# A change to a kernel

A Trainium2 kernel in raw Bass. Each change is traced through the code before it is run; then its result is given, and at the end why.

## The kernel

This version passes the check below. Parts that the changes do not touch are left out, as marked.

~~~python
import numpy as np
import concourse.bass as bass
from concourse import mybir
from contextlib import ExitStack
F32 = mybir.dt.float32
F32R = mybir.dt.float32r
BF16 = mybir.dt.bfloat16
U32 = mybir.dt.uint32
I32 = mybir.dt.int32
ALU = mybir.AluOpType
ACT = mybir.ActivationFunctionType
AX = mybir.AxisListType
P = 128
D = 256
KD = D // P
SEQ = 256
TOKENS = 16 * SEQ
BLK = 512
BS = BLK // SEQ
BT = BLK // P
NB = TOKENS // BLK
# ... lines 22 to 42 left out
    def sb(self, name, shape, dt=F32):
        return self.ctx.enter_context(self.nc.sbuf_tensor(f"{self.phase}_{name}", shape, dt))
    def ps(self, name):
        return self.ctx.enter_context(self.nc.psum_tensor(f"{self.phase}_{name}", [P, 512], F32))
    def sem(self, name):
        self.sems.append(self.nc.alloc_semaphore(name=f"{self.phase}_{name}"))
        return self.sems[-1]
# ... lines 50 to 53 left out
def rwkv_phase(nc, x_t, x_tok, w_rkvo, decay, first_u, mixes, x1):
    with ExitStack() as ctx:
# ... lines 56 to 71 left out
        x_res = s.sb("x_res", [P, BT, D])
        stats = s.sb("stats", [P, BT, 6])
        moments = s.sb("moments", [P, BT, 2])
# ... lines 75 to 84 left out
        res_in = s.sem("res_in")
# ... lines 86 to 94 left out
        projected = [s.sem(f"{q}_projected") for q in ("r", "k", "v")]
# ... lines 96 to 104 left out
        res_added = s.sem("res_added")
# ... lines 106 to 108 left out
        normed = s.sem("normed")
# ... lines 110 to 331 left out
        def _(pe):
# ... lines 333 to 351 left out
            def step_out(blk, c):
# ... lines 353 to 355 left out
                if c == 0 and not (isinstance(blk, int) and blk == 0):
                    pe.wait_ge(res_added, blk)
# ... lines 358 to 381 left out
E = 32
CAP = -(-5 * TOKENS // (4 * E))
CH2 = CAP // 2
SLOTROWS = E * CAP
ROW = D + E + 1
IDCOL = D + E
SUMS = 2
SUMROWS = TOKENS + P
def ffn_phase(nc, ident_dram, wq_gate_up, wq_down, s_gate_up, s_down, empty_rows, slots_dram, sums_dram, x1, x2):
    with ExitStack() as ctx:
# ... lines 392 to 403 left out
        x_res = s.sb("x_res", [P, BT, D])
# ... lines 405 to 408 left out
        y_rows = s.sb("y_rows", [P, BT, D])
        x_out = s.sb("x_out", [P, BT, D])
        stats = s.sb("stats", [P, BT, 6])
        moments = s.sb("moments", [P, BT, 2])
# ... lines 413 to 423 left out
        res_in = s.sem("res_in")
# ... lines 425 to 441 left out
        res_added = s.sem("res_added")
# ... lines 443 to 445 left out
        normed = s.sem("normed")
        block = ctx.enter_context(nc.Block())
        @block.sync
        def _(sp):
# ... lines 450 to 461 left out
            def zero_tables(blk):
                step = SLOTROWS // CH2 // NB
                sp.dma_start(slots_dram[blk * step * CH2:(blk + 1) * step * CH2, :]
                             .rearrange("(b p) d -> p b d", p=CH2),
                             empty[0:CH2, :].rearrange("p (a d) -> p a d", a=1)
                             .to_broadcast([CH2, step, ROW])).then_inc(tables_zeroed, 16)
                at, end = SUMROWS // P * blk // NB, SUMROWS // P * (blk + 1) // NB
                for a in range(SUMS):
                    sp.dma_start(sums_dram[a][at * P:end * P, :].rearrange("(b p) d -> p b d", p=P),
                                 empty[:, 0:D].rearrange("p (a d) -> p a d", a=1)
                                 .to_broadcast([P, end - at, D])).then_inc(tables_zeroed, 16)
            def store(blk):
                sp.wait_ge(normed, blk + 1)
                sp.dma_start(rows(x2, blk), x_out[:, :, :]).then_inc(stored, 16)
            def body(blk, first, last):
# ... lines 477 to 479 left out
                if not first:
                    sp.wait_ge(res_added, blk)
                sp.dma_start(x_res[:, :, :], rows(x1, blk)).then_inc(res_in, 16)
# ... lines 483 to 540 left out
        def _(dve):
# ... lines 542 to 546 left out
            for part in range(2 * KD + 1):
# ... lines 548 to 552 left out
                nc.vector.tensor_scalar(out, src, -ZERO_POINT, None, ALU.add).then_inc(centred_done, 1)
# ... lines 554 to 564 left out
            def layer_norm(blk):
                dve.wait_ge(step_out_done, HC * (blk + 1))
                if not (isinstance(blk, int) and blk == 0):
                    dve.wait_ge(normed, blk)
# ... lines 569 to 574 left out
                dve.wait_ge(res_in, 16 * (blk + 1))
                nc.vector.tensor_tensor(y_rows[:, :, :], y_rows[:, :, :], x_res[:, :, :], ALU.add).then_inc(res_added, 1)
                dve.wait_ge(res_added, blk + 1)
# ... lines 578 to 587 left out
            def apply_norm(blk):
# ... lines 589 to 594 left out
                last.then_inc(normed, 1)
# ... lines 596 to 693 left out
NSEQ = TOKENS // SEQ
HEADS = 16
QLR = 192
KVL = 64
# ... lines 698 to 702 left out
SLOTS = 12
MLAC = 2 * P + KVL + KVL + D
PR = 4
TURN_LAG = 3
SUM_LAG = 4
TURN_BANKS = 3
TOPK = 4
NG = 8
GE = E // NG
TOPG = 3
ROUTE_SCALE = 2.5
PAST_END = 65536.0
# ... lines 715 to 736 stand in the diff
                    router_w, e_bias, counts_dram, earlier_dram, tokens_dram, slots_dram, x2, x3):
    with ExitStack() as ctx:
        s = Scope(nc, ctx, "mla")
# ... lines 740 to 748 left out
        wl_raw = s.sb("wl_raw", [P, KD, LATC])
        wl_part = both("wl", [P, KD, LATC])
        wq_high = s.sb("wq_high", [P, 2, 2 * HEADS * DR], F32R)
# ... lines 752 to 758 stand in the diff
        lat_rstd = s.sb("lat_rstd", [P, 2])
        cq_rows = s.sb("cq_rows", [P, 2, 2 * P])
        k_rows = s.sb("k_rows", [P, 2, KVL + DR])
        k_turn = s.sb("k_turn", [P, 2, 2, DR])
        cq_part = both("cq", [P, 2, SEQ])
# ... lines 764 to 769 left out
        q_cos, q_sin, masked = (after_raw[:, 2 * i:2 * i + 2, :] for i in range(3))
        probs = after_raw[:, 6:6 + PR, :]
        row_sum = s.sb("row_sum", [P, PR, HG])
# ... lines 773 to 779 stand in the diff
        earlier = s.sb("earlier", [P, P], BF16)
        ones = s.sb("ones", [P, P], BF16)
        earlier_f = s.sb("earlier_f", [P, P])
# ... lines 783 to 809 left out
        place_e = s.sb("place_e", [P, 2, TOPK, E])
        place_k = s.sb("place_k", [P, 2, TOPK])
        full = s.sb("full", [P, 2, TOPK])
        slot_f = s.sb("slot_f", [P, 2, TOPK])
        slot_now = s.sb("slot_now", [P, 2, 2 * TOPK], U32)
        stats = s.sb("stats", [P, 2, 6])
        moments = s.sb("moments", [P, 2, 2])
# ... lines 817 to 821 left out
        proj_ps = s.ps("proj")
        turn_ps = [s.ps(f"turn{i}") for i in range(TURN_BANKS)]
        consts_in = s.sem("consts_in")
        pe_in = s.sem("pe_in")
        raw_in = [s.sem("raw_in0"), s.sem("raw_in1")]
        rows_in = s.sem("rows_in")
        res_in = s.sem("res_in")
        stored = s.sem("stored")
        half_set = s.sem("half_set")
        v_zeroed = s.sem("v_zeroed")
        cq_padded = s.sem("cq_padded")
        wl_high = s.sem("wl_high")
        wl_low = s.sem("wl_low")
# ... lines 835 to 839 left out
        turn_filled = s.sem("turn_filled")
        turn_high = s.sem("turn_high")
        turn_read = s.sem("turn_read")
# ... lines 843 to 846 left out
        lat_scaled = s.sem("lat_scaled")
# ... lines 848 to 852 left out
        q_turned = s.sem("q_turned")
# ... lines 854 to 862 left out
        res_added = s.sem("res_added")
# ... lines 864 to 866 left out
        normed = s.sem("normed")
# ... lines 868 to 872 left out
        CONSTS = 16 * 7
        ROUTER_CONSTS = 16 * 6
        def exists(seq):
# ... lines 876 to 881 stand in the diff
        def heads_of(v):
            return (0, range(HG * v, HG * v + HG), P) if v < 4 else (1, range(2 * v - 8, 2 * v - 6), SEQ)
        def group_of(seq, v):
# ... lines 885 to 891 left out
            return v < 4 or v % 2 == 1
        X0, CQ0, K0, X1, Q00, CQ1 = 0, 1, 2, 3, 4, 8
        LAT_PS = [proj_ps, turn_ps[2], o_ps[1], proj_ps]
# ... lines 895 to 901 stand in the diff
        def _(sp):
            sp.dma_start(ident[:, :], ident_dram).then_inc(consts_in, 16)
            sp.dma_start(wl_raw[:, :, :], w_lat.rearrange("(k p) c -> p k c", p=P)).then_inc(consts_in, 16)
# ... lines 905 to 910 left out
            def seq_rows(dram, seq):
                return dram[bass.ds(seq * SEQ, SEQ), :].rearrange("(t p) d -> p t d", p=P)
            sp.dma_start(x_rows[:, :, :], seq_rows(x2, 0)).then_inc(rows_in, 16)
# ... lines 914 to 918 left out
            sp.wait_ge(turn_filled, X0 + 1)
            sp.dma_start(x_rows[:, :, :], seq_rows(x2, 1)).then_inc(rows_in, 16)
# ... lines 921 to 926 left out
            def store(seq):
                sp.wait_ge(normed, seq + 1)
                sp.dma_start(seq_rows(x3, seq), x_out[:, seq % 2, :, 0:D]).then_inc(stored, 16)
            def slot(seq, par, v):
# ... lines 931 to 942 stand in the diff
        def _(pool):
            nc.gpsimd.memset(minus_half[:, :], -0.5).then_inc(half_set, 1)
# ... lines 945 to 949 left out
            def latent_rstd(n):
                pool.wait_ge(squared, n + 1)
                nc.gpsimd.tensor_scalar(mean_sq[:, :], mean_sq[:, :], RMS_EPS, None, ALU.add)\
                    .then_inc(ms_added, 1)
                pool.wait_ge(ms_added, n + 1)
                if isinstance(n, int) and 0 < n < 4:
                    pool.wait_ge(lat_scaled, n)
                nc.gpsimd.tensor_tensor(lat_rstd[:, :], mean_sq[:, :], minus_half[:, :], ALU.pow)\
                    .then_inc(lat_rstd_done, 1)
            def rope_sum(n, tile, c):
                pool.wait_ge(q_turned, n + 1)
                nc.gpsimd.tensor_tensor(
                    q_rows[:, tile, 8 * c:8 * c + 8, KVL:KVL + DR],
                    q_cos[:, c, :].rearrange("p (h d) -> p h d", d=DR),
                    q_sin[:, c, :].rearrange("p (h d) -> p h d", d=DR), ALU.add).then_inc(q_pe_done, 1)
# ... lines 965 to 976 left out
            latent_rstd(0)
            latent_rstd(1)
            pool.wait_ge(wpe_low, 2)
            for c in range(2):
                rope_sum(c, 0, c)
            latent_rstd(2)
            latent_rstd(3)
# ... lines 984 to 1004 stand in the diff
                nc.gpsimd.indirect_dma_start(
                    slots_dram, bass.IndirectOffsetOnAxis(slot_now[:, of % 2, i:i + 1], 0),
# ... lines 1007 to 1014 stand in the diff
        def _(act):
            act.wait_ge(consts_in, CONSTS)
# ... lines 1017 to 1029 left out
            def split_turn(kind, index, of):
                n = TURN_AT[kind, index, of]
                ps = turn_ps[n % TURN_BANKS]
                act.wait_ge(turn_filled, n + 1)
# ... lines 1034 to 1053 left out
            def squares_of(n, ps=proj_ps):
                act.wait_ge(lat_ready, n + 1)
                if not (isinstance(n, int) and n == 0):
                    act.wait_ge(lat_rstd_done, n)
                    act.wait_ge(squared, n)
                nc.scalar.activation(squares[:, 0:QLR], ps[:, 0:QLR], ACT.Square, scale=float(QLR) ** -0.5,
                                     accum_out=mean_sq[:, 0:1])
                nc.scalar.activation(squares[:, QLR:], ps[:, QLR:QLR + KVL], ACT.Square,
                                     scale=float(KVL) ** -0.5, accum_out=mean_sq[:, 1:2]).then_inc(squared, 1)
            def q_abs(n, tile, c, ps=proj_ps):
                act.wait_ge(q_ready, n + 1)
                nc.scalar.activation(q_rows[:, tile, 8 * c:8 * c + 8, 0:KVL],
                                     ps[:, :].rearrange("p (h c) -> p h c", c=KVL), ACT.Copy,
                                     scale=float(DN + DR) ** -0.5).then_inc(q_abs_done, 1)
# ... lines 1068 to 1076 left out
            def exps(seq, v):
# ... lines 1078 to 1080 left out
                if m >= PR:
                    act.wait_ge(turn_filled, TURN_AT["p", (m - PR) % SLOTS, (m - PR) // SLOTS] + 1)
# ... lines 1083 to 1092 left out
            def probs_high(m, v):
                n = TURN_AT["p", v, m // SLOTS]
                act.wait_ge(turn_filled, n + 1)
                if m >= PR:
                    act.wait_ge(summed, group_of((m - PR) // SLOTS, (m - PR) % SLOTS) + 1)
# ... lines 1098 to 1102 left out
            squares_of(0, LAT_PS[0])
            squares_of(1, LAT_PS[1])
            multiplied_high(2)
            multiplied_high(3)
            split_turn("cq", 0, 0)
            split_turn("k", 0, 0)
            values_high(0, 0)
            split_turn("x", 0, 1)
            for c in range(2):
                q_abs(c, 0, c, QUERY_PS[c])
            squares_of(2, LAT_PS[2])
            squares_of(3, LAT_PS[3])
            act.wait_ge(wpe_low, 2)
            for c in range(2):
                q_abs(4 + c, 1, c, QUERY_PS[4 + c])
            for g in range(4):
                split_turn("q0", g, 0)
            split_turn("cq", 0, 1)
# ... lines 1121 to 1147 stand in the diff
            nc.vector.memset(cq_part[1][KVL:, 1, :].bitcast(F32), 0.0).then_inc(cq_padded, 1)
            dve.wait_ge(consts_in, CONSTS)
            dve.wait_ge(wl_high, 1)
# ... lines 1151 to 1170 left out
            def split_turn(kind, index, of):
# ... lines 1172 to 1174 left out
                if kind == "cq":
# ... lines 1176 to 1179 left out
                    last.then_inc(turn_read, 1)
                elif kind == "k":
                    nc.vector.scalar_tensor_tensor(k_part[1][:, of % 2, :], ps[:, 0:SEQ], -1.0,
                                                   k_part[0][:, of % 2, :].bitcast(F32),
                                                   ALU.mult, ALU.subtract).then_inc(turn_read, 1)
                elif kind in ("x", "routed"):
                    part = xt_part if kind == "x" else rt_part
                    nc.vector.tensor_tensor(part[1][:, :, :], ps[:, :].rearrange("p (k t) -> p k t", k=KD),
                                            part[0][:, :, :].bitcast(F32), ALU.subtract).then_inc(turn_read, 1)
                else:
                    where = (slice(None), int(kind[1]), slice(index * 512, (index + 1) * 512))
                    nc.vector.tensor_tensor(q_part[1][where], ps[:, :], q_part[0][where].bitcast(F32),
                                            ALU.subtract).then_inc(turn_read, 1)
            def latent(n, t, ps=proj_ps):
                dve.wait_ge(lat_rstd_done, n + 1)
                wait_reuse(dve, lat_done, n, 2)
                nc.vector.tensor_scalar(cq_rows[:, t, 0:QLR], ps[:, 0:QLR], lat_rstd[:, 0:1], None, ALU.mult)
                nc.vector.tensor_scalar(cq_rows[:, t, QLR:], ps[:, P:QLR], lat_rstd[:, 0:1], None, ALU.mult)
                nc.vector.scalar_tensor_tensor(k_rows[:, t, 0:KVL], ps[:, QLR:QLR + KVL], lat_rstd[:, 1:2],
                                               lnkv[:, :], ALU.mult, ALU.mult)
                at = QLR + KVL
                nc.vector.tensor_tensor(k_turn[:, t, 0, :], ps[:, at:at + DR], rk[:, 0, t, :], ALU.mult)
                for a in range(2):
                    b = at + (1 - a) * (DR // 2)
                    last = nc.vector.tensor_tensor(k_turn[:, t, 1, a * (DR // 2):(a + 1) * (DR // 2)],
                                                   ps[:, b:b + DR // 2],
                                                   rk[:, 1, t, a * (DR // 2):(a + 1) * (DR // 2)], ALU.mult)
                last.then_inc(lat_scaled, 1)
                dve.wait_ge(lat_scaled, n + 1)
                nc.vector.tensor_tensor(k_rows[:, t, KVL:], k_turn[:, t, 0, :], k_turn[:, t, 1, :], ALU.add)\
                    .then_inc(lat_done, 1)
# ... lines 1211 to 1217 left out
            def q_turn(n, ready, tile, c, ps=proj_ps):
                dve.wait_ge(q_ready, ready)
                wait_reuse(dve, q_pe_done, n, 2)
                q = ps[:, :].rearrange("p (h a d) -> p h a d", a=2, d=DR // 2)
                nc.vector.tensor_tensor(q_cos[:, c, :].rearrange("p (h d) -> p h d", d=DR),
                                        ps[:, :].rearrange("p (h d) -> p h d", d=DR),
                                        rq[:, 0, tile:tile + 1, :].to_broadcast([P, 8, DR]), ALU.mult)
                for a in range(2):
                    half = slice(a * (DR // 2), (a + 1) * (DR // 2))
                    last = nc.vector.tensor_tensor(
                        q_sin[:, c, :].rearrange("p (h d) -> p h d", d=DR)[:, :, half], q[:, :, 1 - a, :],
                        rq[:, 1, tile:tile + 1, half].to_broadcast([P, 8, DR // 2]), ALU.mult)
                last.then_inc(q_turned, 1)
            def mask_scores(seq, v):
# ... lines 1232 to 1235 left out
                for i, h in enumerate(heads):
                    last = nc.vector.tensor_tensor_reduce(
# ... lines 1238 to 1240 left out
                        op0=ALU.add, op1=ALU.min, accum_out=least[:, v % 2, i:i + 1])
                last.then_inc(masked_done, 1)
            def probs_low(m, v):
                n = TURN_AT["p", v, m // SLOTS]
                dve.wait_ge(turn_high, SPLITS[n])
                nc.vector.tensor_tensor(p_part[1][:, v % PR, :], turn_ps[n % TURN_BANKS][:, :],
                                        p_part[0][:, v % PR, :].bitcast(F32), ALU.subtract).then_inc(turn_read, 1)
# ... lines 1248 to 1253 left out
                dve.wait_ge(o_high, group + 1)
                nc.vector.tensor_tensor(o_part[1][where], src, o_part[0][where].bitcast(F32), ALU.subtract)\
                    .then_inc(o_low, 1)
            def add_residual(kind, seq):
# ... lines 1258 to 1269 stand in the diff
                    last = nc.vector.bn_aggr(moments[:, t, :], stats[:, t, :])
                last.then_inc(stats_done, 1)
                dve.wait_ge(stats_done, seq + 1)
                nc.vector.tensor_scalar(var_eps[:, :], moments[:, :, 1], LN_EPS, None, ALU.add)\
                    .then_inc(var_done, 1)
            def apply_norm(seq):
                dve.wait_ge(rstd_done, seq + 1)
                if seq >= 2:
# ... lines 1278 to 1284 stand in the diff
                v = nc.vector
                if step > 1:
                    dve.wait_ge(chain, ROUTER_LINKS * seq + step - 1)
                if step == 0:
                    n = TURN_AT["logits", 0, seq]
                    dve.wait_ge(turn_high, SPLITS[n])
                    v.tensor_scalar(odds_sum[:, :, :], odds[:, :, :], 1.0, None, ALU.add).then_inc(turn_read, 1)
                elif step == 1:
                    dve.wait_ge(turn_read, TURN_AT["logits", 0, seq] + 1)
                    v.reciprocal(score[:, :, :], odds_sum[:, :, :]).then_inc(chain, 1)
                elif step == 2:
                    v.tensor_tensor(choice[:, :, :], score[:, :, :], bias[:, :, :], ALU.add).then_inc(chain, 1)
                elif step == 3:
# ... lines 1298 to 1307 left out
                elif step == 6:
                    v.tensor_tensor(group_sum[:, :, :].rearrange("p t g -> p (t g)"), top1[:, :], top2[:, :],
                                    ALU.add).then_inc(chain, 1)
# ... lines 1311 to 1322 left out
                elif step == 10:
                    v.tensor_reduce(group_mask[:, :, :], in_group[:, :, :, :].rearrange("p t k g -> p t g k"),
                                    axis=AX.X, op=ALU.add).then_inc(chain, 1)
# ... lines 1326 to 1330 left out
                elif step == 12:
                    v.tensor_scalar(choice[:, :, :], choice[:, :, :], 0.0, None, ALU.add).then_inc(chain, 1)
# ... lines 1333 to 1338 left out
                elif step == 15:
                    v.tensor_tensor(chosen[:, :, :, :],
# ... lines 1341 to 1343 left out
                                    .to_broadcast([P, 2, TOPK, E]), ALU.is_equal).then_inc(chain, 1)
# ... lines 1345 to 1350 left out
            def route_weight(seq, step):
                v = nc.vector
                dve.wait_ge(chain, ROUTER_LINKS * seq + step - 1)
                if step == 18:
                    v.tensor_tensor(member_score[:, :, :], member[:, :, :], score[:, :, :], ALU.mult)
                    v.tensor_tensor(both_member[:, :], member[:, 0, :], member[:, 1, :], ALU.add).then_inc(chain, 1)
                elif step == 19:
                    v.tensor_reduce(weight_sum[:, :], member_score[:, :, :], axis=AX.X, op=ALU.add)\
                        .then_inc(chain, 1)
                elif step == 20:
                    v.tensor_scalar(weight_sum[:, :], weight_sum[:, :], 1e-20, None, ALU.add).then_inc(chain, 1)
                elif step == 21:
                    v.reciprocal(weight_inv[:, :], weight_sum[:, :]).then_inc(chain, 1)
                elif step == 22:
                    v.tensor_scalar(x_out[:, seq % 2, :, IDCOL:ROW].rearrange("p t a -> p (t a)").bitcast(U32),
                                    token_f[:, :], float(seq * SEQ), None, ALU.add)
                    v.scalar_tensor_tensor(x_out[:, seq % 2, :, D:IDCOL], member_score[:, :, :], ROUTE_SCALE,
                                           weight_inv[:, :].rearrange("p (t a) -> p t a", a=1)
                                           .to_broadcast([P, 2, E]), ALU.mult, ALU.mult).then_inc(chain, 1)
            def route_places(seq):
                n = TURN_AT["places", 0, seq]
                dve.wait_ge(turn_filled, n + 1)
                places = turn_ps[n % TURN_BANKS][:, 0:2 * E].rearrange("p (t a e) -> p t a e", a=1, e=E)\
                    .to_broadcast([P, 2, TOPK, E])
                nc.vector.tensor_tensor(place_e[:, :, :, :], chosen[:, :, :, :], places, ALU.mult)\
                    .then_inc(turn_read, 1)
            def route_slots(seq, step):
                v = nc.vector
                if step == 23:
                    dve.wait_ge(turn_read, TURN_AT["places", 0, seq] + 1)
                    v.tensor_tensor(members[:, :], members[:, :], both_member[:, :], ALU.add)
                    v.tensor_reduce(place_k[:, :, :], place_e[:, :, :, :], axis=AX.X, op=ALU.add)\
                        .then_inc(chain, 1)
                elif step == 24:
                    dve.wait_ge(chain, ROUTER_LINKS * seq + 23)
                    v.tensor_scalar(full[:, :, :], place_k[:, :, :], float(CAP), None, ALU.is_ge)\
                        .then_inc(chain, 1)
                elif step == 25:
                    dve.wait_ge(chain, ROUTER_LINKS * seq + 24)
                    v.scalar_tensor_tensor(slot_f[:, :, :], best_at[:, :, 0:TOPK], float(CAP), place_k[:, :, :],
                                           ALU.mult, ALU.add).then_inc(chain, 1)
                elif step == 26:
                    dve.wait_ge(chain, ROUTER_LINKS * seq + 25)
                    v.scalar_tensor_tensor(slot_now[:, seq % 2, :].rearrange("p (t k) -> p t k", k=TOPK),
                                           full[:, :, :], PAST_END, slot_f[:, :, :], ALU.mult, ALU.add)\
                        .then_inc(chain, 1)
# ... lines 1397 to 1406 left out
            split_turn("x", 0, 1)
            for c in range(2):
                q_turn(c, c + 3, 0, c, QUERY_PS[2 + c])
            latent(2, 0, LAT_PS[2])
            latent(3, 1, LAT_PS[3])
            for c in range(2):
                q_turn(2 + c, c + 7, 1, c, QUERY_PS[6 + c])
            for g in range(4):
                split_turn("q0", g, 0)
            split_turn("cq", 0, 1)
# ... lines 1417 to 1420 left out
            dve.wait_ge(wr_high, 1)
            nc.vector.tensor_tensor(wr_part[1][:, :, :], wr_raw[:, :, :], wr_part[0][:, :, :].bitcast(F32),
# ... lines 1423 to 1475 stand in the diff
                elif kind == "logits":
                    route_choice(of, 0)
                elif kind == "places":
                    route_places(of)
                else:
                    split_turn(kind, index, of)
            over_sequences(slot)
        @block.tensor
        def _(pe):
            pe.wait_ge(consts_in, CONSTS)
            def take_turn(*turn):
                n = TURN_AT[turn]
                if n >= TURN_BANKS:
                    pe.wait_ge(turn_read, n - TURN_BANKS + 1)
                return turn_ps[n % TURN_BANKS]
            def transpose_x(seq):
# ... lines 1492 to 1497 left out
                last.then_inc(turn_filled, 1)
            def transpose_routed(seq):
                pe.wait_ge(normed, seq + 1)
# ... lines 1501 to 1505 left out
                last.then_inc(turn_filled, 1)
            def logits(seq):
                if seq == 0:
                    pe.wait_ge(router_set, 1)
                pe.wait_ge(turn_read, TURN_AT["routed", 0, seq] + 1)
# ... lines 1511 to 1517 left out
                last.then_inc(turn_filled, 1)
            def places(seq):
# ... lines 1520 to 1527 left out
                last.then_inc(turn_filled, 1)
            def latents(n, t, ps=proj_ps):
                for i, (xp, wp) in enumerate(PARTS):
                    for k in range(KD):
                        last = nc.tensor.matmul(ps[:, 0:LATC], xt_part[xp][:, k, t * P:(t + 1) * P],
                                                wl_part[wp][:, k, :], start=(i == 0 and k == 0),
                                                stop=(i == 2 and k == KD - 1))
                last.then_inc(lat_ready, 1)
            def transpose_cq(seq):
# ... lines 1537 to 1542 left out
                last.then_inc(turn_filled, 1)
            def transpose_k(seq):
# ... lines 1545 to 1548 left out
                last.then_inc(turn_filled, 1)
            def queries(tile, c, ps=proj_ps):
                at, cols = slice(tile * P, (tile + 1) * P), slice(c * 512, (c + 1) * 512)
# ... lines 1552 to 1557 left out
            def transpose_q(seq, tile, g):
# ... lines 1559 to 1563 left out
                last.then_inc(turn_filled, 1)
            def project_out(seq, tile):
# ... lines 1566 to 1571 left out
                last.then_inc(turn_filled, 1)
            def scores(seq, par, v):
                m = SLOTS * seq + v
                tile, heads, keys = heads_of(v)
                if v < 4:
                    pe.wait_ge(turn_read, TURN_AT["q0", v, seq] + 1)
                elif v % 2 == 0:
                    pe.wait_ge(turn_read, TURN_AT["q1", v // 2 - 2, seq] + 1)
# ... lines 1580 to 1586 left out
            def transpose_probs(m, v):
# ... lines 1588 to 1592 left out
                last.then_inc(turn_filled, 1)
            def weighted_sums(seq, v):
# ... lines 1595 to 1597 left out
                pe.wait_ge(turn_read, TURN_AT["p", v, seq] + 1)
# ... lines 1599 to 1611 left out
            def multiply(g):
# ... lines 1613 to 1615 left out
                for i in range(HG):
# ... lines 1617 to 1621 left out
                    at = (i % 2) * KVL
# ... lines 1623 to 1629 left out
            pe.wait_ge(turn_read, X0 + 1)
# ... lines 1631 to 1638 left out
            pe.wait_ge(turn_read, CQ0 + 1)
# ... lines 1640 to 1644 left out
            pe.wait_ge(turn_read, X1 + 1)
            latents(2, 0, LAT_PS[2])
            latents(3, 1, LAT_PS[3])
            for c in range(4):
                if c < 2:
                    pe.wait_ge(q_abs_done, c + 1)
                else:
                    pe.wait_ge(q_turned, c - 1)
                if c == 3:
                    pe.wait_ge(lat_scaled, 3)
# ... lines 1655 to 1658 left out
            def sums(seq, v):
                m, of, vs = slot_before(seq, v, SUM_LAG)
                if m >= 0 and completes(vs):
                    weighted_sums(of, vs)
            def slot(seq, par, v):
                m, of, vt = slot_before(seq, v, TURN_LAG)
                if m >= 0:
# ... lines 1666 to 1682 stand in the diff
                    n = 4 * (seq + 1) + 2 * tile
                    if v == 0:
                        pe.wait_ge(turn_read, TURN_AT["cq", 0, seq + 1] + 1)
                        pe.wait_ge(lat_scaled, 2 * (seq + 2))
                    elif c in (1, 2):
                        pe.wait_ge(q_abs_done, n + c)
# ... lines 1689 to 1698 stand in the diff
                elif kind == "k":
                    transpose_k(of)
                elif kind == "x":
                    transpose_x(of)
                elif kind == "cq":
                    transpose_cq(of)
                elif kind == "routed":
                    transpose_routed(of)
                elif kind == "logits":
                    logits(of)
                elif kind == "places":
                    places(of)
                else:
                    project_out(of, int(kind[1]))
            over_sequences(slot)
I = 128
# ... lines 1715 to 1717 left out
RING = 8
# ... lines 1719 to 1721 left out
def moe_phase(nc, ident_dram, w_experts, w_shared, x3, slots_dram, sums_dram, out):
    with ExitStack() as ctx:
# ... lines 1724 to 1729 left out
        x_out = s.sb("x_out", [P, 2, 2, D])
# ... lines 1731 to 1744 left out
        y_rows = s.sb("y_rows", [CH2, RING, 2, D])
        y_in = s.sb("y_in", [P, SUMRING, SUMS, 2, D])
        stats = s.sb("stats", [P, 2, 2, 6])
        moments = s.sb("moments", [P, 2, 2, 2])
# ... lines 1749 to 1794 left out
        normed = s.sem("normed")
# ... lines 1796 to 1798 left out
        def late(n):
            return not isinstance(n, int) or n > 0
# ... lines 1801 to 1825 left out
        def _(sp):
# ... lines 1827 to 1872 left out
            def store(n, i, r):
                sp.wait_ge(normed, n + 1)
                sp.dma_start(out[bass.ds(n * 2 * P, 2 * P), :].rearrange("(t p) d -> p t d", p=P),
                             x_out[:, r % 2, :, :]).then_inc(stored[r % 2], 16)
                if not isinstance(n, int) or n + SUMRING < PAIRS:
                    load_sums(*ring_of(i, r, SUMRING))
# ... lines 1879 to 1882 left out
        def _(pool):
            nc.gpsimd.memset(minus_half[:, :], -0.5).then_inc(consts_set, 1)
            pool.wait_ge(consts_set, 1)
            def add_rows(e, i, r):
                pool.wait_ge(y_copied, e + 1)
                for a in range(2):
# ... lines 1889 to 1891 left out
                    nc.gpsimd.indirect_dma_start(
# ... lines 1893 to 1895 left out
                        compute_op=ALU.add).then_inc(y_added[r][a], 16)
# ... lines 1897 to 1969 left out
        def _(dve):
# ... lines 1971 to 2036 left out
            def combine(n, i, r):
                dve.wait_ge(sums_in[r % SUMRING], 16 * SUMS * (RING // SUMRING * i + r // SUMRING + 1))
                for a in range(SUMS):
# ... lines 2040 to 2042 left out
                    nc.vector.tensor_tensor(pair, y_in[:, r % SUMRING, a, :, :], pair, ALU.add).then_inc(pair_added, 1)
                dve.wait_ge(pair_added, SUMS * n + SUMS)
                for t in range(2):
                    row = total[:, bass.ds(2 * n + t, 1), :].rearrange("p a d -> p (a d)")
                    nc.vector.bn_stats(stats[:, r % 2, t, :], row).then_inc(added, 1)
                if second(n):
                    dve.wait_ge(normed, n - 1)
# ... lines 2050 to 2058 left out
            def apply_norm(n, i, r):
# ... lines 2060 to 2062 left out
                for t in range(2):
                    row = total[:, bass.ds(2 * n + t, 1), :].rearrange("p a d -> p (a d)")
# ... lines 2065 to 2070 left out
        def _(pe):
            pe.wait_ge(consts_in, CONSTS)
            def turn(blk):
                pe.wait_ge(rows_in[blk % 2], 16 * (blk // 2 + 1))
                if late(blk):
                    pe.wait_ge(gate_done, SC * blk)
                for k in range(KD):
                    for j in range(BT):
                        last = nc.tensor.transpose(hid_ps[k][0][:, j * P:(j + 1) * P],
                                                   x_rows[:, blk % 2, j, k * P:(k + 1) * P], ident[:, :])
                last.then_inc(transposed, 1)
# ... lines 2082 to 2111 left out
            def expert_turn(e, i, r):
# ... lines 2113 to 2115 left out
                for k in range(KD):
                    for a in range(2):
                        at = k * CAP + a * CH2
# ... lines 2119 to 2154 left out
def rwkv_attention_moe_program(nc, a, out):
    x1 = nc.dram_tensor("x1", (TOKENS, D), F32).ap()
    x2 = nc.dram_tensor("x2", (TOKENS, D), F32).ap()
    x3 = nc.dram_tensor("x3", (TOKENS, D), F32).ap()
    slots = nc.dram_tensor("slots", (SLOTROWS, ROW), F32).ap()
    sums = [nc.dram_tensor(f"sums{a}", (SUMROWS, D), F32).ap() for a in range(SUMS)]
# ... lines 2161 to 2225 left out
def kernel(**inputs):
# ... lines 2227 to 2231 left out
    aps = {k: nc.dram_tensor(f"in_{k}", arrays[f"in_{k}"].shape, mybir.dt.from_np(arrays[f"in_{k}"].dtype),
                             kind="ExternalInput").ap() for k in laid}
# ... lines 2234 to 2237 left out
~~~

## The check

Each version is built for the chip and then run in the instruction-level simulator with its race detector on. The run must end, and the outputs must be finite and agree with the reference within bounds. A version can fail by a data race, a semaphore race, a deadlock, NaN or inf, wrong values, a read of memory that it has not written, or a refusal by the build. The simulator fills memory that was never written with NaN and refuses most reads of bytes that still belong to an earlier tile. The race detector takes semaphore waits and drains, with what follows from them, as order. Queue order serves between TensorE's matmuls and transposes, except in the row-tile case below; on another engine it does not order a compute instruction's write after an earlier compute instruction's read, whatever the distance. It also counts as data races, when nothing orders them, two engines on one PSUM bank and 32-partition quadrant, reads included; two matmuls from different row tiles of one tiling mode into one bank and quadrant; and two Pool instructions in which different Q7 cores both read or both write the same 16 partitions, the cores being counted from each operand's start partition. A wait on an engine's compute instruction covers its earlier compute instructions. Most reads of SBUF or PSUM bytes last written under another tensor's name are refused, padding included.

## Change 1, to the kernel above

~~~diff
--- before.py
+++ after.py
@@ -715,22 +715,25 @@
 ROUTER_LINKS = 26
 HG = 4
 MASKED = 1e30
-TURNS = (("q1", 0, 0), ("q1", 1, 1), ("q1", 2, 2), ("q1", 3, 3), ("k", 0, 3), ("q0", 0, 4), ("q0", 1, 5),
-         ("y1", 0, 5), ("q0", 2, 6), ("places", 0, 6), ("x", 0, 7), ("q0", 3, 9), ("routed", 0, 9), ("cq", 0, 10),
-         ("logits", 0, 11), ("y0", 0, 11))
-AHEAD = {"q1": 0, "k": 1, "q0": 1, "x": 2, "cq": 2, "y0": 0, "y1": -1, "routed": -1, "logits": -1, "places": -2}
+TURNS = (("q1", 0, 0), ("routed", 0, 0, "late"), ("q1", 1, 1), ("q1", 2, 2), ("logits", 0, 2, "late"), ("q1", 3, 3),
+         ("k", 0, 4), ("q0", 0, 5), ("q0", 1, 6), ("q0", 2, 7), ("x", 0, 7, "late"), ("q0", 3, 8),
+         ("y1", 0, 8, "late"), ("places", 0, 9, "late"), ("y0", 0, 10, "late"), ("cq", 0, 11, "late"))
+AHEAD = {"q1": 0, "k": 1, "q0": 1, "x": 2, "cq": 2, "y0": 0, "y1": -1, "routed": -2, "logits": -2, "places": -2}
 UNSPLIT = ("y0", "y1", "places")
 FIRST_TURNS = (("x", 0, 0), ("cq", 0, 0), ("k", 0, 0), ("x", 0, 1), ("q0", 0, 0), ("q0", 1, 0), ("q0", 2, 0),
                ("q0", 3, 0), ("cq", 0, 1))
-def slot_turns(seq, v):
-    return [(kind, index, seq + AHEAD[kind]) for kind, index, at in TURNS
-            if at == v and 0 <= seq + AHEAD[kind] < NSEQ and (seq < NSEQ or AHEAD[kind] < 0)]
+def slot_turns(seq, v, late):
+    return [(kind, index, seq + AHEAD[kind]) for kind, index, at, *when in TURNS
+            if at == v and (when == ["late"]) == late and 0 <= seq + AHEAD[kind] < NSEQ
+            and (seq < NSEQ or AHEAD[kind] < 0)]
 def turned_in(m):
     m -= TURN_LAG
     return [("p", m % SLOTS, m // SLOTS)] if 0 <= m < SLOTS * NSEQ else []
 ALL_TURNS = list(FIRST_TURNS)
-for of_slot in range(SLOTS * (NSEQ + 2)):
-    ALL_TURNS += turned_in(of_slot) + slot_turns(*divmod(of_slot, SLOTS))
+for of_slot in range(SLOTS * (NSEQ + 3)):
+    ALL_TURNS += turned_in(of_slot)
+    for is_late in (False, True):
+        ALL_TURNS += slot_turns(*divmod(of_slot, SLOTS), is_late)
 TURN_AT = {t: n for n, t in enumerate(ALL_TURNS)}
 SPLITS = [sum(t[0] not in UNSPLIT for t in ALL_TURNS[:n + 1]) for n in range(len(ALL_TURNS))]
 def attention_phase(nc, ident_dram, w_lat, w_heads, w_pe, ln_q, ln_kv, rope_q, rope_k, mask_dram,
@@ -752,7 +755,7 @@
         wq_low = s.sb("wq_low", [P, 2 * HEADS * DR], F32R)
         wvo_part = both("wvo", [P, HEADS // 2, D])
         x_rows = s.sb("x_rows", [P, 2, D])
-        x_res = s.sb("x_res", [P, 2, D])
+        x_res = s.sb("x_res", [P, 2, 2, D])
         xt_part = both("xt", [P, KD, SEQ])
         squares = s.sb("squares", [P, QLR + KVL])
         mean_sq = s.sb("mean_sq", [P, 2])
@@ -773,7 +776,7 @@
         row_inv = s.sb("row_inv", [P, PR, HG])
         p_part = both("p", [P, PR, 512])
         o_part = both("o", [P, 2, HEADS // 2, P])
-        y_rows = s.sb("y_rows", [P, 2, D])
+        y_rows = s.sb("y_rows", [P, 2, 2, D])
         x_out = s.sb("x_out", [P, 2, 2, ROW])
         counts = s.sb("counts", [P, E])
         bias = s.sb("bias", [P, 2, E])
@@ -876,6 +879,15 @@
             return not isinstance(seq, int) or 0 <= seq < NSEQ
         def late(seq):
             return not isinstance(seq, int) or seq > 0
+        def late_turns(seq, v):
+            return slot_turns(*divmod(SLOTS * seq + v - 1, SLOTS), True) if seq + v > 0 else []
+        def projected(seq, v):
+            of, at = divmod(SLOTS * seq + v - 1, SLOTS)
+            if of < 0 or not exists(of + (1 if at < 8 else 2)) or at in (9, 11):
+                return None, None
+            if at < 8:
+                return ("abs" if at % 4 < 2 else "pe"), 8 * (of + 1) + at
+            return "latent", 2 * (of + 2) + (at - 8) // 2
         def slot_before(seq, v, back):
             m = SLOTS * seq + v - back
             return m if m < SLOTS * NSEQ else -1, m // SLOTS, m % SLOTS
@@ -895,7 +907,7 @@
         QUERY_PS = [o_ps[0], score_ps[0], score_ps[1], turn_ps[1], o_ps[0], score_ps[0], score_ps[1], o_ps[1]]
         block = ctx.enter_context(nc.Block())
         def over_sequences(slot):
-            for seq in range(NSEQ + 2):
+            for seq in range(NSEQ + 3):
                 for v in range(SLOTS):
                     slot(seq, seq % 2, v)
         @block.sync
@@ -931,12 +943,12 @@
                 if v == 0 and exists(seq + 2):
                     sp.wait_ge(turn_filled, TURN_AT["x", 0, seq + 1] + 1)
                     sp.dma_start(x_rows[:, :, :], seq_rows(x2, seq + 2)).then_inc(rows_in, 16)
-                if v == 9 and exists(seq):
-                    if late(seq):
-                        sp.wait_ge(res_added, 2 * seq)
-                    sp.dma_start(x_res[:, :, :], seq_rows(x2, seq)).then_inc(res_in, 16)
-                if v == 9 and exists(seq - 1):
-                    store(seq - 1)
+                if v == 0 and exists(seq - 2):
+                    store(seq - 2)
+                if v == 1 and exists(seq):
+                    if seq >= 2:
+                        sp.wait_ge(res_added, 2 * (seq - 1))
+                    sp.dma_start(x_res[:, par, :, :], seq_rows(x2, seq)).then_inc(res_in, 16)
             over_sequences(slot)
             sp.wait_ge(stored, 16 * NSEQ)
         @block.gpsimd
@@ -984,21 +996,20 @@
             for c in range(2):
                 rope_sum(2 + c, 1, c)
             def slot(seq, par, v):
+                kind, n = projected(seq, v)
+                if kind == "latent":
+                    latent_rstd(n)
                 m, of, v1 = slot_before(seq, v, 1)
                 if m >= 0:
                     scale_probs(m, v1)
-                if v in (2, 3, 6, 7) and exists(seq + 1):
-                    tile, c = v // 4, v % 4 - 2
-                    pool.wait_ge(turn_filled, TURN_AT[f"q{tile}", 3, seq] + 1)
-                    rope_sum(4 * (seq + 1) + 2 * tile + c, tile, c)
-                if v in (8, 9) and exists(seq + 2):
-                    latent_rstd(2 * (seq + 2) + v - 8)
-                if v == 7 and exists(seq - 1):
+                if kind == "pe":
+                    of, tile, c = n // 8, n % 8 // 4, n % 4 - 2
+                    pool.wait_ge(turn_filled, TURN_AT[f"q{tile}", 3, of - 1] + 1)
+                    rope_sum(4 * of + 2 * tile + c, tile, c)
+                if v == 10 and exists(seq - 1):
                     norm_rstd(seq - 1)
-                if v >= 9 and exists(seq - 2):
-                    scatter(seq - 2, v - 9)
-                if v < 5 and exists(seq - 3):
-                    scatter(seq - 3, v + 3)
+                if v < 2 * TOPK and exists(seq - 3):
+                    scatter(seq - 3, v)
             def scatter(of, i):
                 if i == 0:
                     pool.wait_ge(chain, ROUTER_LINKS * (of + 1))
@@ -1007,8 +1018,6 @@
                     x_out[:, of % 2, i // TOPK, :], None, bounds_check=SLOTROWS - 1, oob_is_err=False)\
                     .then_inc(scattered[of % 2], 16)
             over_sequences(slot)
-            for i in range(3, 2 * TOPK):
-                scatter(NSEQ - 1, i)
             for par in range(2):
                 pool.wait_ge(scattered[par], 16 * 2 * TOPK * (NSEQ // 2))
         @block.scalar
@@ -1121,27 +1130,28 @@
             act.wait_ge(router_in, ROUTER_CONSTS)
             nc.scalar.activation(wr_part[0][:, :, :], wr_raw[:, :, :], ACT.Copy).then_inc(wr_high, 1)
             def slot(seq, par, v):
+                for t in late_turns(seq, v):
+                    if t[0] not in UNSPLIT:
+                        split_turn(*t)
+                kind, n = projected(seq, v)
+                if kind == "abs":
+                    of, tile, c = n // 8, n % 8 // 4, n % 4
+                    act.wait_ge(turn_filled, TURN_AT[f"q{tile}", 3, of - 1] + 1)
+                    q_abs(n, tile, c)
+                elif kind == "latent":
+                    squares_of(n)
                 m, of, vt = slot_before(seq, v, TURN_LAG)
                 if m >= 0:
                     probs_high(m, vt)
                 m, of, vs = slot_before(seq, v, SUM_LAG + 1)
                 if m >= 0 and completes(vs):
                     sums_high(of, vs)
-                if v in (8, 9) and exists(seq + 2):
-                    squares_of(2 * (seq + 2) + v - 8)
-                turns = [t for t in slot_turns(seq, v) if t[0] not in UNSPLIT]
-                for t in turns[:1]:
+                for t in slot_turns(seq, v, False):
                     split_turn(*t)
                 if exists(seq):
                     exps(seq, v)
-                if v in (0, 1, 4, 5) and exists(seq + 1):
-                    tile, c = v // 4, v % 4
-                    act.wait_ge(turn_filled, TURN_AT[f"q{tile}", 3, seq] + 1)
-                    q_abs(8 * (seq + 1) + 4 * tile + c, tile, c)
                 if v == 6 and exists(seq + 1):
                     values_high(seq + 1, 1 - par)
-                for t in turns[1:]:
-                    split_turn(*t)
             over_sequences(slot)
         @block.vector
         def _(dve):
@@ -1258,12 +1268,13 @@
                 n, tile = TURN_AT[kind, 0, seq], int(kind[1])
                 dve.wait_ge(turn_filled, n + 1)
                 dve.wait_ge(res_in, 16 * (seq + 1))
-                if tile == 0 and late(seq):
-                    dve.wait_ge(normed, seq)
-                nc.vector.tensor_tensor(y_rows[:, tile, :], turn_ps[n % TURN_BANKS][:, 0:D], x_res[:, tile, :], ALU.add)\
+                if tile == 0 and seq >= 2:
+                    dve.wait_ge(normed, seq - 1)
+                row = y_rows[:, seq % 2, tile, :]
+                nc.vector.tensor_tensor(row, turn_ps[n % TURN_BANKS][:, 0:D], x_res[:, seq % 2, tile, :], ALU.add)\
                     .then_inc(res_added, 1)
                 dve.wait_ge(res_added, 2 * seq + tile + 1)
-                nc.vector.bn_stats(stats[:, tile, :], y_rows[:, tile, :]).then_inc(turn_read, 1)
+                nc.vector.bn_stats(stats[:, tile, :], row).then_inc(turn_read, 1)
             def layer_norm(seq):
                 dve.wait_ge(turn_read, TURN_AT["y1", 0, seq] + 1)
                 for t in range(2):
@@ -1278,7 +1289,7 @@
                     dve.wait_ge(stored, 16 * (seq - 1))
                     dve.wait_ge(scattered[seq % 2], 16 * 2 * TOPK * (seq // 2))
                 for t in range(2):
-                    last = nc.vector.tensor_scalar(x_out[:, seq % 2, t, 0:D], y_rows[:, t, :], moments[:, t, 0:1],
+                    last = nc.vector.tensor_scalar(x_out[:, seq % 2, t, 0:D], y_rows[:, seq % 2, t, :], moments[:, t, 0:1],
                                                    rstd[:, t:t + 1], ALU.subtract, ALU.mult)
                 last.then_inc(normed, 1)
             def route_choice(seq, step):
@@ -1423,53 +1434,51 @@
                                     ALU.subtract).then_inc(router_set, 1)
             def slot(seq, par, v):
                 routed = exists(seq - 2)
+                for t in late_turns(seq, v):
+                    turn(*t)
+                kind, n = projected(seq, v)
+                if kind == "pe":
+                    of, tile, c = n // 8, n % 8 // 4, n % 4 - 2
+                    q_turn(4 * of + 2 * tile + c, n + 1, tile, c)
                 if exists(seq):
                     mask_scores(seq, v)
-                if routed and v == 0:
-                    route_choice(seq - 2, 1)
-                if routed and v < 6:
-                    route_choice(seq - 2, 3 * v + 2)
+                if routed and 3 <= v < 9:
+                    route_choice(seq - 2, 3 * v - 8)
+                if routed and v in (9, 10):
+                    route_weight(seq - 2, 3 * v - 8)
+                if routed and v == 11:
+                    route_slots(seq - 2, 25)
                 m, of, v1 = slot_before(seq, v, 1)
                 if m >= 0:
                     invert_sums(m, v1)
                 m, of, vt = slot_before(seq, v, TURN_LAG)
                 if m >= 0:
                     probs_low(m, vt)
-                if routed and v < 5:
-                    route_choice(seq - 2, 3 * v + 3)
-                if routed and v == 5:
-                    route_weight(seq - 2, 18)
+                if routed and 3 <= v < 9:
+                    route_choice(seq - 2, 3 * v - 7)
+                if routed and v == 9:
+                    route_weight(seq - 2, 20)
+                if routed and v in (10, 11):
+                    route_slots(seq - 2, 3 * v - 7)
+                if kind == "latent":
+                    latent(n, n % 2)
                 m, of, vs = slot_before(seq, v, SUM_LAG + 1)
                 if m >= 0 and completes(vs):
                     sums_low(of, vs)
-                if routed and v < 5:
-                    route_choice(seq - 2, 3 * v + 4)
-                if routed and v in (6, 7):
-                    route_weight(seq - 2, 2 * v + 7)
-                if v == 8 and exists(seq + 2):
-                    latent(2 * (seq + 2), 0)
-                turns = slot_turns(seq, v)
-                for t in turns[:1]:
+                if routed and 3 <= v < 8:
+                    route_choice(seq - 2, 3 * v - 6)
+                if routed and v in (8, 9):
+                    route_weight(seq - 2, 3 * v - 6)
+                if routed and v == 10:
+                    route_slots(seq - 2, 24)
+                for t in slot_turns(seq, v, False):
                     turn(*t)
-                if v == 9 and exists(seq + 2):
-                    latent(2 * (seq + 2) + 1, 1)
-                if v in (2, 3, 6, 7) and exists(seq + 1):
-                    tile, c = v // 4, v % 4 - 2
-                    n = 2 * tile + c
-                    q_turn(4 * (seq + 1) + n, 8 * (seq + 1) + 4 * tile + c + 3, tile, c)
                 if v == 6 and exists(seq + 1):
                     values_low(seq + 1, 1 - par)
-                if v == 6 and exists(seq - 1):
+                if v == 9 and exists(seq - 1):
                     layer_norm(seq - 1)
-                if v == 8 and exists(seq - 1):
+                if v == 11 and exists(seq - 1):
                     apply_norm(seq - 1)
-                for t in turns[1:]:
-                    turn(*t)
-                if routed and v in (6, 7):
-                    route_weight(seq - 2, 2 * v + 8)
-                if routed and v == 8:
-                    for step in range(23, 27):
-                        route_slots(seq - 2, step)
             def turn(kind, index, of):
                 if kind in ("y0", "y1"):
                     add_residual(kind, of)
@@ -1666,17 +1675,10 @@
                     transpose_probs(m, vt)
                 if exists(seq):
                     scores(seq, par, v)
-                if v in (8, 9) and exists(seq + 2):
-                    if v == 8:
-                        pe.wait_ge(turn_read, TURN_AT["x", 0, seq + 2] + 1)
-                        pe.wait_ge(q_turned, 4 * (seq + 2))
-                    else:
-                        pe.wait_ge(lat_scaled, 2 * (seq + 2) + 1)
-                    latents(2 * (seq + 2) + v - 8, v - 8)
-                turns = slot_turns(seq, v)
-                if v == 11:
-                    sums(seq, v)
-                for t in turns[:1]:
+                for t in slot_turns(seq, v, False):
+                    turn(*t)
+                sums(seq, v)
+                for t in slot_turns(seq, v, True):
                     turn(*t)
                 if v < 8 and exists(seq + 1):
                     tile, c = v // 4, v % 4
@@ -1689,10 +1691,13 @@
                     else:
                         pe.wait_ge(q_turned, n + (1 if c == 3 else 0))
                     queries(tile, c)
-                if v != 11:
-                    sums(seq, v)
-                for t in turns[1:]:
-                    turn(*t)
+                if v in (8, 10) and exists(seq + 2):
+                    if v == 8:
+                        pe.wait_ge(turn_read, TURN_AT["x", 0, seq + 2] + 1)
+                        pe.wait_ge(q_turned, 4 * (seq + 2))
+                    else:
+                        pe.wait_ge(lat_scaled, 2 * (seq + 2) + 1)
+                    latents(2 * (seq + 2) + (v - 8) // 2, (v - 8) // 2)
             def turn(kind, index, of):
                 if kind in ("q0", "q1"):
                     transpose_q(of, int(kind[1]), index)
~~~

### Trace

1. Hunks in order.
- `TURNS`/`AHEAD`: new slots, a "late" class, `routed` and `logits` two sequences behind. `ALL_TURNS` per slot is p, early, late, over 19 sequences. Touches `turn_ps`, `turn_filled`, `turn_high`, `turn_read`.
- `x_res`, `y_rows`: [P,2,D] to [P,2,2,D], 2 KiB more per partition each.
- New `late_turns`, `projected`; the loop runs to `NSEQ + 3`.
- SP: store at v=0 for seq-2; `x_res` load at v=1, `res_added` wait only for seq>=2.
- Pool: `latent_rstd` and `rope_sum` follow `projected`; `norm_rstd` at 10; scatters at v<8 for seq-3; tail loop removed.
- ACT: late splits, `q_abs`, `squares_of` at the slot start.
- DVE: parity indices, `normed` wait lowered to seq-1, router steps and norms moved.
- PE: early turns, sums, late turns, queries, latents at 8 and 10.

2. Do the turn counters rise in `ALL_TURNS` order? PE issues p, early, late. ACT and DVE in slot v do the late turns of v-1, then p, then early. The sequence is the same. Slot 8 holds p, q0.3, y1. `take_turn` for y1 needs the read three turns back, x of slot 7, which DVE does first in slot 8. No cycle arises there.

3. `proj_ps`. Slot (0,0) queries give `q_ready` 9. `projected(0,1)` is ("abs", 8), and `q_abs` waits for 9. At (0,3), n=10: `q_turn(4, 11, 0, 0)`; the old ready value was 8+0+0+3=11, equal. PE at v=3 waits `q_turned` 5, produced by that call. Latents at v=8 wait `q_turned` 8, the q_turn of DVE slot 8. Latent n=4 is squared in ACT slot 9, Pool slot 9 takes the power, DVE slot 9 scales. PE v=10 waits `lat_scaled` 5 and (1,0) waits 6. ACT and DVE reads of the bank are separated by `lat_rstd_done`. At seq 14, v=0 waits 32, the total. `projected(14,9)` returns None because sequence 16 does not exist.

4. Router chain. v=3 runs steps 1,2,3; v=8 runs 16,17,18; v=9 runs 19,20,21; v=10 runs 22,23,24; v=11 runs 25,26. That is 26 increments in order, matching `ROUTER_LINKS`. Step 0 runs at the start of slot 3 and `route_places` at the start of slot 10, ahead of steps 1 and 23. The waits inside `places` are left out.

5. Scatters. With 19 sequences, seq 3..18 scatter sequences 0..15, 8 each, so 64 per parity, as the final wait needs. `apply_norm(2)` at (3,11) waits `scattered[0]` 128, issued at (3,0..7) after `chain` 26 from (2,11). The removed tail loop held only the wait-free calls i=3..7. Step 26 for sequence 2 rewrites `slot_now[:, 0]` after that same wait.

6. `y_rows`, `stats`, `moments`. y0(s) runs at (s,11), y1(s) at (s+1,9), so `res_added` counts 2s+1, 2s+2 fit. y0(2) overwrites parity 0 after `normed` >= 1, the read by `apply_norm(0)`. `stats[:, 0]` is rewritten at (s+1,11) after `dve.wait_ge(stats_done, seq + 1)` at (s+1,9). `moments` is rewritten by `layer_norm(s)` after the `res_added` self-wait of y1(s), which covers the earlier `apply_norm(s-1)`. Both parities are written under their names before any read.

7. `x_res` reuse. The load for seq 2 waits `res_added` 2, which is y1(0), the last reader of parity 0. The write is ordered after the read.

8. `res_in`, one semaphore, now serving two buffers. Question: can `dve.wait_ge(res_in, 16 * (seq + 1))` be met by parts of two loads?
- Load 0 issues at SP (0,1).
- SP (1,0) waits only for the x turn of sequence 2, PE slot (0,7), and loads `x_rows`. `exists(-1)` is false, so there is no store and no `normed` wait.
- SP (1,1): `seq >= 2` is false, so load 1 issues at once.
- The first wait on `res_in` (value 16) is y0(0) in DVE slot (0,11), behind the PE turn of (0,10).
- The chain SP, x turn, `turn_read` at (0,7) passes no `res_in` wait. The old code held load 1 behind `res_added` 2; that wait is gone for seq 1.

The Trainium skill, DMA: Bandwidth & Descriptors, states that completion is not in order per issuing engine. It also states that a later DMA's early per-engine increments can fill a count meant for an earlier one on the same semaphore. So 16 can be 8 from load 0 and 8 from load 1. No later SP transfer is waited on before (0,11) either: the `x_rows` load of (1,0) is consumed at (1,7), and the load of (0,0) precedes load 0. The suspicion stays open, and the read of `x_res[:, 0, 0, :]` depends on it.

9. Later trips of `res_in`. Load 2 follows `store(0)`, which waits `normed` 1. `apply_norm(0)` sits at the end of (1,11), after y0(1) waited for 32. Load 15 likewise follows `normed` 14. Only the pair 0/1 is exposed.

10. `stored` has a similar shape and has to be resolved against step 8. `apply_norm(2)` waits 16 while `store(1)` may be in flight. By the same page, each DMA engine's increment lands after that engine's earlier writes. `store(0)` at (2,0) is followed by the 128-partition load 2 at (2,1), spread over all 16 engines. DVE waits for it in full (48) at (2,11), then `normed` 2 releases `store(1)`. That gives store 0 an order before store 1, which the `res_in` pair lacks. If the detector instead counted transfers of one queue as ordered, step 8 would go unreported; the printed rules name only waits and drains.

11. Remaining places. `o_part` tile 1 is read by y1 at PE (s,8) and next written in ACT slot 10, after ACT waited `turn_filled` for p of slot 9. `q_abs` and `rope_sum` wait for the q.3 turn of the previous sequence, at (s-1,8) or (s,3), before their slots. The new operands keep their engines and memories, at most one PSUM input each. The SBUF total cannot be formed, since most shapes are left out; growth is 4 KiB.

12. Weighing. Counters, banks and reuse close on printed lines, and no wait cycle appears. The one open item is the wait for 16 on `res_in` at (0,11), which loads 0 and 1 can meet together; it arises in the first sequence. A report of it as a data race on `x_res` ranks second, and a refusal for space is a small chance. The forecast is a semaphore race, with a pass as the main alternative if the detector tolerates same-queue transfers.

Verdict before the run: it fails with a semaphore race (chance of passing: 38 in 100).

### Result

The version failed with a semaphore race.

~~~text
SemaphoreRace: DVE (I-14960) waits for semaphore $105 mla_res_in >= 16, which can be met by SP (I-10865) (incremented it to 16) and also by SP (I-10868) (incremented it to 32): on hardware the wait may pass after either.
~~~

## Trying a fix

Step 8 found it: the message's wait is the 16 in y0(0); I-10865 and I-10868 are loads 0 and 1 on `res_in`. One semaphore per `x_res` half keeps the early load. `stored` keeps the order of step 10.

~~~diff
--- before.py
+++ after.py
@@ -829,5 +829,5 @@
         raw_in = [s.sem("raw_in0"), s.sem("raw_in1")]
         rows_in = s.sem("rows_in")
-        res_in = s.sem("res_in")
+        res_in = [s.sem("res_in0"), s.sem("res_in1")]
         stored = s.sem("stored")
         half_set = s.sem("half_set")
@@ -949,5 +949,5 @@
                     if seq >= 2:
                         sp.wait_ge(res_added, 2 * (seq - 1))
-                    sp.dma_start(x_res[:, par, :, :], seq_rows(x2, seq)).then_inc(res_in, 16)
+                    sp.dma_start(x_res[:, par, :, :], seq_rows(x2, seq)).then_inc(res_in[par], 16)
             over_sequences(slot)
             sp.wait_ge(stored, 16 * NSEQ)
@@ -1268,5 +1268,5 @@
                 n, tile = TURN_AT[kind, 0, seq], int(kind[1])
                 dve.wait_ge(turn_filled, n + 1)
-                dve.wait_ge(res_in, 16 * (seq + 1))
+                dve.wait_ge(res_in[seq % 2], 16 * (seq // 2 + 1))
                 if tile == 0 and seq >= 2:
                     dve.wait_ge(normed, seq - 1)
~~~

Load 2 is the next to count on `res_in[0]`, and it waits `res_added` 2, after both waits for 16; later loads of each parity repeat this. The full count 32 of load 2 still precedes `normed` 2, so `store(1)` keeps its order. One semaphore is added. The main risk is a fault that this one hid, in `stored` or in a left-out wait. Chance of passing: 77 in 100.

The patched version passed the check.

The pass confirms that one semaphore per `x_res` half clears the race and that no later fault stood behind it in the simulator; the patched version was not run on a chip. It cures the fault at the cost of one more semaphore, with load 1 still early and no wait added.

## Why change 1 failed

The rule comes from the Trainium skill, DMA: Bandwidth & Descriptors: each DMA engine posts its own increment, so two transfers in flight on one semaphore can fill a count together while part of the first is still stale. Before the change, `sp.wait_ge(res_added, 2 * seq)` held load 1 until DVE had passed its waits for load 0.

A chip could be harmed too: if some engines finish both loads before another finishes load 0, the count can reach 16 early and `add_residual` can add stale `x_res` rows (not run).

The trace in hindsight. Step 8 decided it. The result settles the doubt in steps 10 and 12: the detector does not treat these two same-queue transfers as ordered. It also settles space, since the build accepted the 4 KiB growth.

The single `stored` semaphore of step 10 remains in the patched version. The checker accepts it, but no message confirms the reason given.

Steps resting on left-out lines include step 3 (the body of `queries`), step 4 (the waits in `places`, and some increments in `route_choice`), step 8 (where `x_rows` is waited on, in `transpose_x`) and step 11 (`o_part` timing, `sums_high`).

To carry over. When a DMA-filled buffer is doubled and its reuse wait is relaxed by one trip, check on every trip, the first ones included, whether the second load's increments are ordered after the consumer's wait for the first or after the increments that this wait counts. If they are ordered after neither, add such an order or give each slot in flight its own semaphore.
